# Reassignment of the PSUM banks in a graph-network residual-norm kernel, with the matching semaphore waits

A Trainium2 kernel in raw Bass, reviewed for correctness before it was run.

## The reference

~~~python
import numpy as np
import jax
import jax.numpy as jnp
def _softmax(x, axis=-1):
    return jax.nn.softmax(x, axis=axis)
def _gelu(x):
    return jax.nn.gelu(x, approximate=True)
def _silu(x):
    return jax.nn.silu(x)
def _sigmoid(x):
    return jax.nn.sigmoid(x)
def _layernorm(x, axis=-1, eps=1e-05):
    m = jnp.mean(x, axis=axis, keepdims=True)
    v = jnp.var(x, axis=axis, keepdims=True)
    return (x - m) / jnp.sqrt(v + eps)
def _scatter_add(tgt, idx, src, axis=0):
    return tgt.at[idx].add(src)
def _segment_sum(src, seg, n):
    return jax.ops.segment_sum(src, seg, n)
kernel_name = 'mk_gnn_resnorm_d1_gnn_r32_450faa'
def setup_inputs(seed: int=0):
    np.random.seed(seed)
    _w = jnp.asarray
    def _rec_inputs():
        import jax
        import jax.numpy as jnp
        _gk = jax.random.key(seed)
        x = -0.000202 + 1 * jax.random.normal(jax.random.fold_in(_gk, 1), (3125, 128), jnp.float32)
        _s = jax.random.randint(jax.random.fold_in(_gk, 2), (25000,), 0, 3125, jnp.int32)
        _d = jax.random.randint(jax.random.fold_in(_gk, 3), (25000,), 0, 3125, jnp.int32)
        _loop = jnp.arange(3125, dtype=jnp.int32)
        src = jnp.concatenate([_s, _d, _loop])
        dst = jnp.concatenate([_d, _s, _loop])
        _o = jnp.argsort(dst, stable=True)
        src = src[_o]
        dst = dst[_o]
        edge_attr_32 = -5.3897e-05 + 0.999841 * jax.random.normal(jax.random.fold_in(_gk, 12), (53125, 32), jnp.float32)
        return (x, src, dst, edge_attr_32)
    x, src, dst, edge_attr_32 = _rec_inputs()
    def _L0_gnn_setup():
        import jax, jax.numpy as jnp
        import numpy as np
        N = 50000
        E = 25000
        DN = 128
        DE = 32
        BN = 128
        H = 128
        DO = 128
        SLOPE = 0.2
        def _lrelu(x):
            return jax.nn.leaky_relu(x, SLOPE)
        key = jax.random.key(seed)
        ks = jax.random.split(key, 30)
        def w(k, i, o):
            return jax.random.normal(k, (i, o), jnp.float32) / np.float32(np.sqrt(i))
        def b(k, o):
            return jax.random.normal(k, (o,), jnp.float32) * 0.01
        node_feat = jax.random.normal(ks[0], (N, DN), jnp.float32)
        e_feat = jax.random.normal(ks[1], (E, DE), jnp.float32)
        src = jax.random.randint(ks[2], (E,), 0, N)
        dst = jax.random.randint(ks[3], (E,), 0, N)
        return {'node_feat': node_feat, 'e_feat': e_feat, 'src': src, 'dst': dst, 'We': w(ks[4], DE, BN), 'be': b(ks[5], BN), 'Ws': w(ks[6], DN, BN), 'bs': b(ks[7], BN), 'Wd': w(ks[8], DN, BN), 'bd': b(ks[9], BN), 'T1': w(ks[10], BN, BN), 'tb1': b(ks[11], BN), 'T2': w(ks[12], BN, BN), 'tb2': b(ks[13], BN), 'Wpd': w(ks[14], DN, H), 'bpd': b(ks[15], H), 'Wpe': w(ks[16], BN, H), 'bpe': b(ks[17], H), 'P1': w(ks[18], H, H), 'pb1': b(ks[19], H), 'P2': w(ks[20], H, H), 'pb2': b(ks[21], H), 'P3': w(ks[22], H, DO), 'pb3': b(ks[23], DO)}
    _L0_gnn_all = _L0_gnn_setup()
    _L0_gnn_in = {k: v for k, v in _L0_gnn_all.items() if k in ('We', 'be', 'Ws', 'bs', 'Wd', 'bd', 'T1', 'tb1', 'T2', 'tb2', 'Wpd', 'bpd', 'Wpe', 'bpe', 'P1', 'pb1', 'P2', 'pb2', 'P3', 'pb3')}
    del _L0_gnn_all
    return {'x': x, 'src': src, 'dst': dst, 'edge_attr_32': edge_attr_32, 'L0_gnn_We': _L0_gnn_in['We'], 'L0_gnn_be': _L0_gnn_in['be'], 'L0_gnn_Ws': _L0_gnn_in['Ws'], 'L0_gnn_bs': _L0_gnn_in['bs'], 'L0_gnn_Wd': _L0_gnn_in['Wd'], 'L0_gnn_bd': _L0_gnn_in['bd'], 'L0_gnn_T1': _L0_gnn_in['T1'], 'L0_gnn_tb1': _L0_gnn_in['tb1'], 'L0_gnn_T2': _L0_gnn_in['T2'], 'L0_gnn_tb2': _L0_gnn_in['tb2'], 'L0_gnn_Wpd': _L0_gnn_in['Wpd'], 'L0_gnn_bpd': _L0_gnn_in['bpd'], 'L0_gnn_Wpe': _L0_gnn_in['Wpe'], 'L0_gnn_bpe': _L0_gnn_in['bpe'], 'L0_gnn_P1': _L0_gnn_in['P1'], 'L0_gnn_pb1': _L0_gnn_in['pb1'], 'L0_gnn_P2': _L0_gnn_in['P2'], 'L0_gnn_pb2': _L0_gnn_in['pb2'], 'L0_gnn_P3': _L0_gnn_in['P3'], 'L0_gnn_pb3': _L0_gnn_in['pb3']}
def reference(x, src, dst, edge_attr_32, L0_gnn_We, L0_gnn_be, L0_gnn_Ws, L0_gnn_bs, L0_gnn_Wd, L0_gnn_bd, L0_gnn_T1, L0_gnn_tb1, L0_gnn_T2, L0_gnn_tb2, L0_gnn_Wpd, L0_gnn_bpd, L0_gnn_Wpe, L0_gnn_bpe, L0_gnn_P1, L0_gnn_pb1, L0_gnn_P2, L0_gnn_pb2, L0_gnn_P3, L0_gnn_pb3):
    import jax
    import jax.numpy as jnp
    def _L0_gnn_ref(node_feat, e_feat, src, dst, We, be, Ws, bs, Wd, bd, T1, tb1, T2, tb2, Wpd, bpd, Wpe, bpe, P1, pb1, P2, pb2, P3, pb3):
        import jax, jax.numpy as jnp
        import numpy as np
        N = 50000
        E = 25000
        DN = 128
        DE = 32
        BN = 128
        H = 128
        DO = 128
        SLOPE = 0.2
        def _lrelu(x):
            return jax.nn.leaky_relu(x, SLOPE)
        n = node_feat.shape[0]
        e_in = e_feat @ We + be + (node_feat[src] @ Ws + bs) + (node_feat[dst] @ Wd + bd)
        e_emb = _lrelu(e_in @ T1 + tb1) @ T2 + tb2
        message = jax.ops.segment_sum(e_emb, dst, num_segments=n)
        h = node_feat @ Wpd + bpd + (message @ Wpe + bpe)
        h = _lrelu(h) @ P1 + pb1
        h = _lrelu(h) @ P2 + pb2
        out = _lrelu(h) @ P3 + pb3
        return out
    x = _layernorm(x + _L0_gnn_ref(x, edge_attr_32, src, dst, L0_gnn_We, L0_gnn_be, L0_gnn_Ws, L0_gnn_bs, L0_gnn_Wd, L0_gnn_bd, L0_gnn_T1, L0_gnn_tb1, L0_gnn_T2, L0_gnn_tb2, L0_gnn_Wpd, L0_gnn_bpd, L0_gnn_Wpe, L0_gnn_bpe, L0_gnn_P1, L0_gnn_pb1, L0_gnn_P2, L0_gnn_pb2, L0_gnn_P3, L0_gnn_pb3), axis=-1)
    return x
_drawn_inputs = setup_inputs
def setup_inputs(seed=0):
    import zlib
    import numpy as np
    out = dict(_drawn_inputs(seed))
    spreads = {}
    factors = {'L0_gnn_be': 5.778,
     'L0_gnn_bs': 6.138,
     'L0_gnn_bd': 6.043,
     'L0_gnn_tb1': 7.046,
     'L0_gnn_tb2': 3.825,
     'L0_gnn_bpd': 64.0,
     'L0_gnn_bpe': 64.0,
     'L0_gnn_pb1': 54.045,
     'L0_gnn_pb2': 33.854,
     'L0_gnn_pb3': 23.27}
    for name, (base, spread) in spreads.items():
        noise = np.random.default_rng([zlib.crc32(name.encode()), seed]).standard_normal(out[name].shape)
        drawn = base * np.exp(spread * noise) if base else spread * noise
        out[name] = jnp.asarray(drawn.astype(out[name].dtype))
    for name, factor in factors.items():
        out[name] = (out[name] * factor).astype(out[name].dtype)
    return out
~~~

## The kernel before

This version failed with a data race:

~~~text
PsumBankConflict: PSUM bank conflict (core 0): DVE READ(ps_s) and the earlier PE WRITE(ps_s) both use PSUM bank 7, partitions 0-31, and nothing orders them: the earlier instruction is PE instruction #18 and engine DVE is only synchronized with PE instructions through #9. Two engines may not access one 2048-byte PSUM bank within the same 32-partition quadrant at the same time, reads included and whether or not their bytes overlap (here partitions 0-95 on PE and 0-95 on DVE): the bank is one single-ported RAM per partition and the hardware does not arbitrate. On trn2 the NEFF runs to completion and NRT reports TRAINIUM_NC_ERROR_TYPE_PSUM_COLLISION (NRT_EXEC_COMPLETED_WITH_ERR, code 1004), a colliding read can return corrupted data and a colliding Activation or DVE write is mostly dropped; measured for every pairing of a PE write, an Activation read or write and a DVE read or write in one block, clean across quadrants and across banks. Order the two with a semaphore wait, or put them on different banks. (neuron-cc's scheduler fences such pairs, in a pass concourse does not run; Tile serializes the accesses to each PSUM bank.)
Prior Instruction I-411 :  PE Matmult wait:S[xwin_in1]>=16 out=[dt.float32@ps_s_set+128:[[512, 96], [1, 128]]] in=[dt.float32@w_dst_set:[[128, 128], [1, 128]], dt.float32@xwin_set+96:[[384, 128], [1, 96]]] start_tensor_calc=True stop_tensor_calc=True tile_size=(128, 128) tile_position=(0, 0)  update:S[win_mm]++1
[cut]
~~~

~~~python
from contextlib import ExitStack
import concourse.bass as bass
from concourse import mybir
F32 = mybir.dt.float32
I32 = mybir.dt.int32
ALU = mybir.AluOpType
ACT = mybir.ActivationFunctionType
AX = mybir.AxisListType
P = 128
NODES, EDGES, EDIM = 3125, 53125, 32
TILES = 4
GROUPS = 4
GROUP = TILES * P
STEPS = -(-EDGES // (GROUPS * GROUP))
NG = STEPS * GROUPS
SHIFT = 30
WIN = 96
SLAB = GROUPS * SHIFT
SPAN = SLAB - SHIFT + WIN
LEFT = NG // 2 * SHIFT + WIN // 2 - (NG + 1) * GROUP * NODES // (2 * EDGES)
SLABS = STEPS + 1
COLS = SLABS * SLAB
SLOPE = 0.2
EPS = 1e-5
CHUNK = 512
NCH = -(-COLS // CHUNK)
assert NODES + LEFT < SHIFT * (NG - 1) + WIN and NODES + LEFT < COLS
W_NAMES = ["WsT", "WdT", "T1", "T2T", "Wpe", "Wpd", "P1", "P2", "P3"]
B_NAMES = ["be", "bs", "bd", "tb2", "bpd", "bpe", "pb1", "pb2"]
def gnn_resnorm(nc, x, xT, srcT, dstT, eT, weights, WeT, bcols, brows, out):
    with ExitStack() as ctx:
        def sb(name, shape, dt=F32):
            return ctx.enter_context(nc.sbuf_tensor(name, shape, dt))
        def psum(name, shape):
            return ctx.enter_context(nc.psum_tensor(name, shape, F32))
        def sem(name):
            return ctx.enter_context(nc.semaphore(name))
        w_sb = sb("w_sb", [P, len(W_NAMES), P])
        wet_sb = sb("wet_sb", [P, EDIM])
        bc_sb = sb("bc_sb", [P, len(B_NAMES)])
        br_sb = sb("br_sb", [1, 2, P])
        xwin = sb("xwin", [P, GROUPS, WIN])
        xslab = sb("xslab", [P, SLAB])
        dst_i = sb("dst_i", [P, NG * TILES], I32)
        dst_f = sb("dst_f", [P, NG * TILES])
        rel = sb("rel", [P, NG, TILES])
        base_f = sb("base_f", [P, NG, TILES])
        bad = sb("bad", [P, NG * TILES])
        badsum = sb("badsum", [P, 1])
        flag = sb("flag", [1, 1], I32)
        iota_f = sb("iota_f", [P, CHUNK])
        ident = sb("ident", [P, P])
        ones = sb("ones", [P, P])
        bsum = sb("bsum", [P, 2])
        hbias = sb("hbias", [P, 1])
        eps_sb = sb("eps_sb", [P, 1])
        w_src = sb("w_src", [P, P])
        w_dst = sb("w_dst", [P, P])
        w_msg = sb("w_msg", [P, P])
        c_rows = sb("c_rows", [P, P])
        deg_w = sb("deg_w", [1, P])
        idx = sb("idx", [P, 2, 2 * TILES], I32)
        xg = sb("xg", [P, GROUPS, TILES, P])
        xgt = sb("xgt", [P, 2, GROUP])
        oh = sb("oh", [P, GROUPS, TILES, WIN])
        ohsum = sb("ohsum", [P, GROUPS, WIN])
        lhs = sb("lhs", [P, GROUPS, GROUP])
        rhs = sb("rhs", [P, GROUPS, P])
        h_low = sb("h_low", [P, 2, GROUP])
        h_sb = sb("h_sb", [P, 2, GROUP])
        macc = sb("macc", [P, SPAN])
        dacc = sb("dacc", [1, SPAN])
        mslab = sb("mslab", [P, SLAB])
        dslab = sb("dslab", [1, SLAB])
        hid_in = sb("hid_in", [P, 3, SLAB])
        hid = sb("hid", [P, 3, SLAB])
        stats = sb("stats", [SLAB, 6])
        mv = sb("mv", [SLAB, 2])
        sd = sb("sd", [SLAB, 1])
        rstd = sb("rstd", [SLAB, 1])
        y_raw = sb("y_raw", [SLAB, P])
        y_sb = sb("y_sb", [SLAB, P])
        gidx = sb("gidx", [P, 2, TILES], I32)
        gdst = sb("gdst", [P, TILES])
        gpre = sb("gpre", [P, P])
        goh = sb("goh", [P, CHUNK])
        mfull = sb("mfull", [P, NCH * CHUNK])
        dfull = sb("dfull", [1, NCH * CHUNK])
        ps_x = psum("ps_x", [P, 2, GROUP])
        ps_oh = psum("ps_oh", [P, 2, GROUP])
        ps_h = psum("ps_h", [P, 2, GROUP])
        ps_m = psum("ps_m", [P, 4, P])
        ps_s = psum("ps_s", [P, 4, P])
        w_in, dst_in, b_in = sem("w_in"), sem("dst_in"), sem("b_in")
        xwin_in = [sem(f"xwin_in{g}") for g in range(GROUPS)]
        xslab_in = sem("xslab_in")
        iota_done = sem("iota_done")
        ident_zero, ident_done, ones_done = sem("ident_zero"), sem("ident_done"), sem("ones_done")
        bias_done = sem("bias_done")
        setup_mm, setup_copied = sem("setup_mm"), sem("setup_copied")
        rel_step, bad_done, flag_mm, flag_done = sem("rel_step"), sem("bad_done"), sem("flag_mm"), sem("flag_done")
        acc_clear = sem("acc_clear")
        idx_in = [sem(f"idx_in{h}") for h in range(2)]
        gathered = [sem(f"gathered{g}") for g in range(GROUPS)]
        e_in = [sem(f"e_in{g}") for g in range(GROUPS)]
        xg_turned, xg_copied = sem("xg_turned"), sem("xg_copied")
        oh_ready, ohsum_ready = sem("oh_ready"), sem("ohsum_ready")
        oh_turned, oh_copied = sem("oh_turned"), sem("oh_copied")
        win_mm, win_ready = sem("win_mm"), sem("win_ready")
        pre_done, h_scaled, h_ready = sem("pre_done"), sem("h_scaled"), sem("h_ready")
        seg_done, m_added = sem("seg_done"), sem("m_added")
        acc_moved, slab_ready = sem("acc_moved"), sem("slab_ready")
        layer_mm, layer_biased, layer_act = sem("layer_mm"), sem("layer_biased"), sem("layer_act")
        stats_done, var_done, sd_done, rstd_done = sem("stats_done"), sem("var_done"), sem("sd_done"), sem("rstd_done")
        y_ready, y_out = sem("y_ready"), sem("y_out")
        g_in, g_gath, g_turned, g_copied = sem("g_in"), sem("g_gath"), sem("g_turned"), sem("g_copied")
        g_pre, g_added, g_h = sem("g_pre"), sem("g_added"), sem("g_h")
        g_dst, g_oh, g_mm, g_acc = sem("g_dst"), sem("g_oh"), sem("g_mm"), sem("g_acc")
        g_clear = sem("g_clear")
        def W(name):
            return w_sb[:, W_NAMES.index(name), :]
        def B(name, n=1):
            k = B_NAMES.index(name)
            return bc_sb[:, k:k + n]
        def wait(eng, s, value):
            if not isinstance(value, int) or value > 0:
                eng.wait_ge(s, value)
        block = ctx.enter_context(nc.Block())
        @block.sync
        def _(sp):
            def load_idx(i, half):
                for g in (2 * half, 2 * half + 1):
                    wait(sp, gathered[g], 16 * TILES * i)
                c = (i * (GROUPS * TILES)) + half * 2 * TILES
                sp.dma_start(idx[:, half, :], srcT[:, bass.ds(c, 2 * TILES)]).then_inc(idx_in[half], 16)
            def load_xslab(s, col):
                wait(sp, layer_mm, s * 4)
                sp.dma_start(xslab[:, :], xT[:, bass.ds(col, SLAB)]).then_inc(xslab_in, 16)
            def load_group(i, g):
                n = i * GROUPS + g
                wait(sp, win_mm, n - GROUPS + 1)
                sp.dma_start(xwin[:, g, :], xT[:, bass.ds(i * SLAB + g * SHIFT, WIN)]).then_inc(xwin_in[g], 16)
                wait(sp, pre_done, n - GROUPS + 1)
                sp.dma_start(lhs[WIN:P, g, :], eT[n]).then_inc(e_in[g], 16)
            def store(s):
                sp.wait_ge(y_ready, s + 1)
                sp.dma_start(out[bass.ds(s * SLAB, SLAB), :], y_sb[:, :]).then_inc(y_out, 16)
            load_idx(0, 0)
            load_idx(0, 1)
            sp.dma_start(w_sb[:, :, :], weights).then_inc(w_in, 16)
            sp.dma_start(dst_i[:, :], dstT).then_inc(dst_in, 16)
            sp.dma_start(wet_sb[:, :], WeT).then_inc(b_in, 16)
            sp.dma_start(bc_sb[:, :], bcols).then_inc(b_in, 16)
            sp.dma_start(br_sb[:, :, :], brows).then_inc(b_in, 16)
            def step(i, first, last):
                if not first:
                    load_xslab(i - 1, (i - 1) * SLAB)
                for g in range(GROUPS):
                    load_group(i, g)
                    if g >= 2 and not last:
                        load_idx(i + 1, g - 2)
            step(0, True, False)
            with sp.Fori(1, STEPS - 1) as i:
                step(i, False, False)
                store(i - 1)
            step(STEPS - 1, False, True)
            for s in range(STEPS - 2, SLABS):
                if s >= STEPS - 1:
                    load_xslab(s, s * SLAB)
                store(s)
            sp.wait_ge(y_out, 16 * SLABS)
            sp.wait_ge(flag_done, 1)
            wrong = sp.value_load(flag[0:1, 0:1], min_val=0, max_val=EDGES)
            with sp.If(wrong > 0):
                with sp.Fori(0, NG) as n:
                    sp.wait_ge(g_mm, n * (TILES * NCH))
                    sp.wait_ge(g_dst, n)
                    sp.dma_start(gidx[:, 0, :], srcT[:, bass.ds(n * TILES, TILES)]).then_inc(g_in, 16)
                    sp.dma_start(gidx[:, 1, :], dstT[:, bass.ds(n * TILES, TILES)]).then_inc(g_in, 16)
                    sp.dma_start(lhs[WIN:P, 0, :], eT[n]).then_inc(g_in, 16)
                with sp.Fori(0, SLABS) as s:
                    load_xslab(s + SLABS, s * SLAB)
                    sp.wait_ge(y_ready, s + SLABS + 1)
                    sp.dma_start(out[bass.ds(s * SLAB, SLAB), :], y_sb[:, :]).then_inc(y_out, 16)
                sp.wait_ge(y_out, 32 * SLABS)
        @block.gpsimd
        def _(pool):
            bound, zero = pool.alloc_register("bound"), pool.alloc_register("nothing")
            pool.reg_mov(zero, 0)
            def gather(i, g):
                n = i * GROUPS + g
                wait(pool, xg_turned, n - GROUPS + 1)
                if g % 2 == 0:
                    pool.wait_ge(idx_in[g // 2], (i + 1) * 16)
                pool.reg_add(bound, zero, NODES - 1)
                for j in range(TILES):
                    col = (g % 2) * TILES + j
                    pool.indirect_dma_start(
                        out=xg[:, g, j, :], out_offset=None, in_=x[:, :],
                        in_offset=bass.IndirectOffsetOnAxis(ap=idx[:, g // 2, col:col + 1], axis=0),
                        bounds_check=bound, oob_is_err=True).then_inc(gathered[g], 16)
            pool.iota(iota_f[:, :], [[1, CHUNK]], base=0, channel_multiplier=0,
                      allow_small_or_imprecise_dtypes=True).then_inc(iota_done, 1)
            pool.iota(base_f[:, :, :], [[SHIFT, NG], [0, TILES]], base=0, channel_multiplier=0,
                      allow_small_or_imprecise_dtypes=True).then_inc(iota_done, 1)
            pool.memset(ident[:, :], 0.0).then_inc(ident_zero, 1)
            pool.wait_ge(ident_zero, 1)
            pool.affine_select(out=ident[:, :], in_=ident[:, :], compare_op=ALU.not_equal, fill=1.0,
                               base=0, pattern=[[-1, P]], channel_multiplier=1).then_inc(ident_done, 1)
            for g in range(GROUPS):
                gather(0, g)
            with pool.Fori(1, STEPS) as i:
                for g in range(GROUPS):
                    gather(i, g)
            pool.wait_ge(flag_done, 1)
            wrong = pool.value_load(flag[0:1, 0:1], min_val=0, max_val=EDGES)
            with pool.If(wrong > 0):
                with pool.Fori(0, NG) as n:
                    pool.wait_ge(g_in, (n + 1) * 48)
                    pool.wait_ge(g_turned, n * TILES)
                    pool.reg_add(bound, zero, NODES - 1)
                    for side in range(2):
                        for j in range(TILES):
                            pool.indirect_dma_start(
                                out=xg[:, side, j, :], out_offset=None, in_=x[:, :],
                                in_offset=bass.IndirectOffsetOnAxis(ap=gidx[:, side, j:j + 1], axis=0),
                                bounds_check=bound, oob_is_err=True).then_inc(g_gath, 16)
        @block.tensor
        def _(pe):
            pe.wait_ge(w_in, 16)
            pe.wait_ge(b_in, 48)
            pe.wait_ge(bias_done, 1)
            pe.wait_ge(ones_done, 1)
            pe.matmul(ps_x[:, 0, 0:P], W("WsT"), W("T1"), start=True, stop=True).then_inc(setup_mm, 1)
            pe.matmul(ps_x[:, 0, P:2 * P], W("WdT"), W("T1"), start=True, stop=True).then_inc(setup_mm, 1)
            pe.matmul(ps_x[:, 0, 2 * P:3 * P], W("T2T"), W("Wpe"), start=True, stop=True).then_inc(setup_mm, 1)
            pe.matmul(ps_x[:, 1, 0:P], bsum[:, 1:2].to_broadcast([P, P]), W("T1"), start=True, stop=False)
            pe.matmul(ps_x[:, 1, 0:P], ones[0:1, :], br_sb[0:1, 0, :], start=False, stop=True).then_inc(setup_mm, 1)
            pe.matmul(ps_x[0:1, 1, P:2 * P], B("tb2"), W("Wpe"), start=True, stop=True).then_inc(setup_mm, 1)
            pe.matmul(ps_h[WIN:P, 0, 0:P], wet_sb[:, :], W("T1"), start=True, stop=True).then_inc(setup_mm, 1)
            pe.wait_ge(bad_done, 1)
            pe.matmul(ps_m[0:1, 0, 0:1], badsum[:, :], ones[:, 0:1], start=True, stop=True).then_inc(flag_mm, 1)
            pe.wait_ge(flag_done, 1)
            pe.wait_ge(setup_copied, 9)
            pe.wait_ge(ident_done, 1)
            def window(i, g):
                n = i * GROUPS + g
                wait(pe, win_ready, n - 1)
                pe.wait_ge(xwin_in[g], (i + 1) * 16)
                pe.matmul(ps_s[0:WIN, g % 2, :], xwin[:, g, :], w_dst[:, :],
                          start=True, stop=True).then_inc(win_mm, 1)
            def turn(i, g):
                n = i * GROUPS + g
                pe.wait_ge(oh_ready, n + 1)
                wait(pe, oh_copied, n - 1)
                for j in range(TILES):
                    mm = pe.transpose(ps_oh[0:WIN, g % 2, j * P:(j + 1) * P], oh[:, g, j, :], ident[:, :])
                mm.then_inc(oh_turned, 1)
                pe.wait_ge(gathered[g], (i + 1) * (16 * TILES))
                wait(pe, xg_copied, n - 1)
                for j in range(TILES):
                    mm = pe.transpose(ps_x[:, g % 2, j * P:(j + 1) * P], xg[:, g, j, :], ident[:, :])
                mm.then_inc(xg_turned, 1)
            def pre(i, g):
                n = i * GROUPS + g
                pe.wait_ge(xg_copied, n + 1)
                pe.wait_ge(oh_copied, n + 1)
                pe.wait_ge(win_ready, n + 1)
                pe.wait_ge(e_in[g], (i + 1) * 16)
                wait(pe, h_ready, n - 1)
                for j in range(TILES):
                    c = slice(j * P, (j + 1) * P)
                    pe.matmul(ps_h[:, g % 2, c], xgt[:, g % 2, c], w_src[:, :], start=True, stop=False)
                    mm = pe.matmul(ps_h[:, g % 2, c], lhs[:, g, c], rhs[:, g, :], start=False, stop=True)
                mm.then_inc(pre_done, 1)
            def seg(i, g):
                n = i * GROUPS + g
                pe.wait_ge(h_ready, n + 1)
                pe.wait_ge(ohsum_ready, n + 1)
                wait(pe, m_added, n - 1)
                for j in range(TILES):
                    pe.matmul(ps_m[:, g % 2, 0:WIN], h_sb[:, g % 2, j * P:(j + 1) * P], oh[:, g, j, :],
                              start=(j == 0), stop=(j == TILES - 1))
                pe.matmul(ps_m[0:1, 2 + g % 2, 0:WIN], ones[:, 0:1], ohsum[:, g, :],
                          start=True, stop=True).then_inc(seg_done, 1)
            def layer(s, k):
                o = ps_s[:, 2 + k % 2, 0:SLAB]
                if k == 0:
                    pe.wait_ge(slab_ready, s + 1)
                    pe.wait_ge(xslab_in, s * 16 + 16)
                    pe.matmul(o, W("Wpd"), xslab[:, :], start=True, stop=False)
                    pe.matmul(o, w_msg[:, :], mslab[:, :], start=False, stop=False)
                    pe.matmul(o, deg_w[0:1, :], dslab[0:1, :], start=False, stop=True).then_inc(layer_mm, 1)
                elif k < 3:
                    pe.wait_ge(layer_act, s * 3 + k)
                    if k == 1:
                        wait(pe, y_ready, s)
                    pe.matmul(o, W(f"P{k}"), hid[:, k - 1, :], start=True, stop=True).then_inc(layer_mm, 1)
                else:
                    pe.wait_ge(layer_act, s * 3 + 3)
                    o = ps_s[0:SLAB, 3, :]
                    pe.matmul(o, hid[:, 2, :], W("P3"), start=True, stop=False)
                    pe.matmul(o, ones[0:1, 0:SLAB], br_sb[0:1, 1, :], start=False, stop=False)
                    pe.matmul(o, xslab[:, :], ident[:, :], start=False, stop=True).then_inc(layer_mm, 1)
            def step(i, first):
                for g in range(GROUPS):
                    window(i, g)
                    turn(i, g)
                    if g >= 2 and not first:
                        layer(i - 1, 2 * (g - 2))
                    if g >= 1:
                        pre(i, g - 1)
                    elif not first:
                        pre(i - 1, GROUPS - 1)
                    if g >= 2 and not first:
                        layer(i - 1, 2 * (g - 2) + 1)
                    if g >= 2:
                        seg(i, g - 2)
                    elif not first:
                        seg(i - 1, g + GROUPS - 2)
            step(0, True)
            with pe.Fori(1, STEPS) as i:
                step(i, False)
            pre(STEPS - 1, GROUPS - 1)
            seg(STEPS - 1, GROUPS - 2)
            seg(STEPS - 1, GROUPS - 1)
            for s in range(STEPS - 1, SLABS):
                for k in range(4):
                    layer(s, k)
            wrong = pe.value_load(flag[0:1, 0:1], min_val=0, max_val=EDGES)
            with pe.If(wrong > 0):
                with pe.Fori(0, NG) as n:
                    pe.wait_ge(g_gath, (n + 1) * (32 * TILES))
                    pe.wait_ge(g_in, (n + 1) * 48)
                    for j in range(TILES):
                        m = n * TILES + j
                        pe.wait_ge(g_copied, m)
                        pe.transpose(ps_x[:, 0, 0:P], xg[:, 0, j, :], ident[:, :])
                        pe.transpose(ps_x[:, 0, P:2 * P], xg[:, 1, j, :], ident[:, :]).then_inc(g_turned, 1)
                        pe.wait_ge(g_copied, m + 1)
                        pe.matmul(ps_h[:, 0, 0:P], xgt[:, 0, 0:P], w_src[:, :], start=True, stop=False)
                        pe.matmul(ps_h[:, 0, 0:P], xgt[:, 0, P:2 * P], w_dst[:, :], start=False, stop=False)
                        pe.matmul(ps_h[:, 0, 0:P], lhs[WIN:P, 0, j * P:(j + 1) * P], rhs[WIN:P, 0, :],
                                  start=False, stop=True).then_inc(g_pre, 1)
                        pe.wait_ge(g_h, m + 1)
                        for c in range(NCH):
                            k = m * NCH + c
                            pe.wait_ge(g_oh, k + 1)
                            pe.wait_ge(g_acc, k)
                            pe.matmul(ps_x[:, 1, :], h_sb[:, 0, 0:P], goh[:, :], start=True, stop=True)
                            pe.matmul(ps_h[0:1, 1, :], ones[:, 0:1], goh[:, :], start=True,
                                      stop=True).then_inc(g_mm, 1)
                with pe.Fori(0, SLABS) as s:
                    for k in range(4):
                        layer(s + SLABS, k)
        @block.scalar
        def _(act):
            def copy_x(i, g):
                n = i * GROUPS + g
                act.wait_ge(xg_turned, n + 1)
                wait(act, pre_done, n - 1)
                act.activation(xgt[:, g % 2, :], ps_x[:, g % 2, :], ACT.Copy).then_inc(xg_copied, 1)
            def scale(i, g):
                n = i * GROUPS + g
                act.wait_ge(pre_done, n + 1)
                wait(act, h_ready, n - 1)
                act.activation(h_low[:, g % 2, :], ps_h[:, g % 2, :], ACT.Copy, scale=SLOPE).then_inc(h_scaled, 1)
            def layer_out(s, k):
                act.wait_ge(layer_mm, s * 4 + (k + 1))
                b = [hbias[:, :], B("pb1"), B("pb2")][k]
                act.activation(hid_in[:, k, :], ps_s[:, 2 + k % 2, 0:SLAB], ACT.Identity,
                               bias=b).then_inc(layer_biased, 1)
            def deviation(s):
                act.wait_ge(var_done, s + 1)
                act.activation(sd[:, :], mv[:, 1:2], ACT.Sqrt, bias=eps_sb[0:SLAB, :]).then_inc(sd_done, 1)
            def step(i, first):
                for g in range(GROUPS):
                    copy_x(i, g)
                    if g >= 2 and not first:
                        layer_out(i - 1, 2 * (g - 2))
                    if g >= 1:
                        scale(i, g - 1)
                    elif not first:
                        scale(i - 1, GROUPS - 1)
                    if g == 2 and not first:
                        layer_out(i - 1, 1)
                if not first:
                    deviation(i - 1)
            act.wait_ge(bias_done, 3)
            step(0, True)
            with act.Fori(1, STEPS) as i:
                step(i, False)
            scale(STEPS - 1, GROUPS - 1)
            for s in range(STEPS - 1, SLABS):
                for k in range(3):
                    layer_out(s, k)
                deviation(s)
            act.wait_ge(flag_done, 1)
            wrong = act.value_load(flag[0:1, 0:1], min_val=0, max_val=EDGES)
            with act.If(wrong > 0):
                with act.Fori(0, NG * TILES) as m:
                    act.wait_ge(g_turned, m + 1)
                    act.activation(xgt[:, 0, 0:2 * P], ps_x[:, 0, 0:2 * P], ACT.Copy).then_inc(g_copied, 1)
                with act.Fori(0, SLABS) as s:
                    for k in range(3):
                        layer_out(s + SLABS, k)
                    deviation(s + SLABS)
        @block.vector
        def _(dve):
            dve.memset(ones[:, :], 1.0).then_inc(ones_done, 1)
            dve.memset(eps_sb[:, :], EPS)
            dve.memset(macc[:, :], 0.0).then_inc(acc_clear, 1)
            dve.memset(dacc[:, :], 0.0).then_inc(acc_clear, 1)
            dve.wait_ge(b_in, 48)
            dve.tensor_tensor(bsum[:, 0:1], B("be"), B("bs"), ALU.add).then_inc(setup_copied, 1)
            dve.wait_ge(setup_copied, 1)
            dve.tensor_tensor(bsum[:, 1:2], bsum[:, 0:1], B("bd"), ALU.add).then_inc(bias_done, 1)
            dve.tensor_tensor(hbias[:, :], B("bpd"), B("bpe"), ALU.add).then_inc(bias_done, 2)
            dve.wait_ge(dst_in, 16)
            dve.tensor_scalar(dst_f[:, :], dst_i[:, :], float(LEFT), None, ALU.add).then_inc(rel_step, 1)
            dve.wait_ge(rel_step, 1)
            dve.wait_ge(iota_done, 2)
            relv = rel[:, :, :].rearrange("p n j -> p (n j)")
            dve.tensor_tensor(relv, dst_f[:, :], base_f[:, :, :].rearrange("p n j -> p (n j)"),
                              ALU.subtract).then_inc(rel_step, 1)
            dve.wait_ge(rel_step, 2)
            dve.tensor_scalar(bad[:, :], relv, 0.0, None, ALU.is_lt).then_inc(rel_step, 1)
            dve.wait_ge(rel_step, 3)
            dve.scalar_tensor_tensor(out=bad[:, :], in0=relv, scalar=float(WIN - 1), in1=bad[:, :],
                                     op0=ALU.is_gt, op1=ALU.add).then_inc(rel_step, 1)
            dve.wait_ge(rel_step, 4)
            dve.tensor_reduce(badsum[:, :], bad[:, :], AX.X, ALU.add).then_inc(bad_done, 1)
            dve.wait_ge(setup_mm, 6)
            dve.tensor_copy(w_src[:, :], ps_x[:, 0, 0:P]).then_inc(setup_copied, 1)
            dve.tensor_copy(w_dst[:, :], ps_x[:, 0, P:2 * P]).then_inc(setup_copied, 1)
            dve.tensor_copy(w_msg[:, :], ps_x[:, 0, 2 * P:3 * P]).then_inc(setup_copied, 1)
            dve.tensor_copy(c_rows[:, :], ps_x[:, 1, 0:P]).then_inc(setup_copied, 1)
            dve.tensor_copy(deg_w[0:1, :], ps_x[0:1, 1, P:2 * P]).then_inc(setup_copied, 1)
            for g in range(GROUPS):
                cp = dve.tensor_copy(rhs[WIN:P, g, :], ps_h[WIN:P, 0, 0:P])
                if g < 3:
                    cp.then_inc(setup_copied, 1)
                else:
                    cp.then_inc(acc_clear, 1)
            dve.wait_ge(flag_mm, 1)
            dve.tensor_copy(flag[:, :], ps_m[0:1, 0, 0:1]).then_inc(flag_done, 1)
            dve.wait_ge(acc_clear, 3)
            dve.wait_ge(setup_copied, 9)
            def one_hot(i, g):
                n = i * GROUPS + g
                wait(dve, seg_done, n - GROUPS + 1)
                dve.tensor_tensor(
                    oh[:, g, :, :], iota_f[:, None, 0:WIN].to_broadcast([P, TILES, WIN]),
                    rel[:, bass.ds(n, 1), :].rearrange("p a j -> p (a j)")[:, :, None].to_broadcast([P, TILES, WIN]),
                    ALU.is_equal).then_inc(oh_ready, 1)
                dve.wait_ge(oh_ready, n + 1)
                dve.tensor_reduce(ohsum[:, g, :], oh[:, g, :, :].rearrange("p j w -> p w j"), AX.X,
                                  ALU.add).then_inc(ohsum_ready, 1)
            def operands(i, g):
                n = i * GROUPS + g
                dve.wait_ge(win_mm, n + 1)
                wait(dve, pre_done, n - GROUPS + 1)
                dve.tensor_tensor(rhs[0:WIN, g, :], ps_s[0:WIN, g % 2, :], c_rows[0:WIN, :],
                                  ALU.add).then_inc(win_ready, 1)
                dve.wait_ge(oh_turned, n + 1)
                dve.tensor_copy(lhs[0:WIN, g, :], ps_oh[0:WIN, g % 2, :]).then_inc(oh_copied, 1)
            def hidden(i, g):
                n = i * GROUPS + g
                dve.wait_ge(h_scaled, n + 1)
                wait(dve, seg_done, n - 1)
                dve.tensor_tensor(h_sb[:, g % 2, :], ps_h[:, g % 2, :], h_low[:, g % 2, :], ALU.max).then_inc(h_ready, 1)
            def layer_out(s, k):
                dve.wait_ge(layer_biased, s * 3 + (k + 1))
                dve.scalar_tensor_tensor(out=hid[:, k, :], in0=hid_in[:, k, :], scalar=SLOPE, in1=hid_in[:, k, :],
                                         op0=ALU.mult, op1=ALU.max).then_inc(layer_act, 1)
            def add_sums(i, g, moves):
                n = i * GROUPS + g
                dve.wait_ge(seg_done, n + 1)
                wait(dve, acc_moved, moves)
                wait(dve, m_added, n)
                o = g * SHIFT
                dve.tensor_tensor(macc[:, o:o + WIN], macc[:, o:o + WIN], ps_m[:, g % 2, 0:WIN], ALU.add)
                dve.tensor_tensor(dacc[:, o:o + WIN], dacc[:, o:o + WIN], ps_m[0:1, 2 + g % 2, 0:WIN],
                                  ALU.add).then_inc(m_added, 1)
            def close_slab(s):
                dve.wait_ge(m_added, (s + 1) * GROUPS)
                wait(dve, layer_mm, s * 4)
                dve.tensor_copy(mslab[:, :], macc[:, 0:SLAB])
                dve.tensor_copy(dslab[:, :], dacc[:, 0:SLAB]).then_inc(slab_ready, 1)
                dve.tensor_copy(macc[:, 0:SPAN - SLAB], macc[:, SLAB:SPAN])
                dve.tensor_copy(dacc[:, 0:SPAN - SLAB], dacc[:, SLAB:SPAN])
                dve.memset(macc[:, SPAN - SLAB:SPAN], 0.0)
                dve.memset(dacc[:, SPAN - SLAB:SPAN], 0.0).then_inc(acc_moved, 1)
            def normalize(s):
                y = ps_s[0:SLAB, 3, :]
                dve.wait_ge(layer_mm, s * 4 + 4)
                dve.bn_stats(stats[:, :], y).then_inc(stats_done, 1)
                dve.wait_ge(stats_done, s + 1)
                dve.tensor_copy(y_raw[:, :], y)
                dve.bn_aggr(mv[:, :], stats[:, :]).then_inc(var_done, 1)
                dve.wait_ge(sd_done, s + 1)
                dve.reciprocal(rstd[:, :], sd[:, :]).then_inc(rstd_done, 1)
                dve.wait_ge(rstd_done, s + 1)
                wait(dve, y_out, s * 16)
                dve.tensor_scalar(y_sb[:, :], y_raw[:, :], mv[:, 0:1], rstd[:, 0:1], ALU.subtract,
                                  ALU.mult).then_inc(y_ready, 1)
            def step(i, first):
                for g in range(GROUPS):
                    one_hot(i, g)
                    operands(i, g)
                    if g >= 2 and not first:
                        layer_out(i - 1, 2 * (g - 2))
                    if g >= 1:
                        hidden(i, g - 1)
                    elif not first:
                        hidden(i - 1, GROUPS - 1)
                    if g == 2 and not first:
                        layer_out(i - 1, 1)
                    if g >= 2:
                        add_sums(i, g - 2, i)
                    elif not first:
                        add_sums(i - 1, g + GROUPS - 2, i - 1)
                    if g == 1 and not first:
                        close_slab(i - 1)
                if not first:
                    normalize(i - 1)
            step(0, True)
            with dve.Fori(1, STEPS) as i:
                step(i, False)
            hidden(STEPS - 1, GROUPS - 1)
            for g in (GROUPS - 2, GROUPS - 1):
                add_sums(STEPS - 1, g, STEPS - 1)
            close_slab(STEPS - 1)
            for k in range(3):
                layer_out(STEPS - 1, k)
            normalize(STEPS - 1)
            dve.wait_ge(acc_moved, STEPS)
            dve.wait_ge(layer_mm, 4 * (STEPS - 1) + 1)
            dve.tensor_copy(mslab[:, :], macc[:, 0:SLAB])
            dve.tensor_copy(dslab[:, :], dacc[:, 0:SLAB]).then_inc(slab_ready, 1)
            for k in range(3):
                layer_out(STEPS, k)
            normalize(STEPS)
            wrong = dve.value_load(flag[0:1, 0:1], min_val=0, max_val=EDGES)
            with dve.If(wrong > 0):
                dve.memset(mfull[:, :], 0.0).then_inc(g_clear, 1)
                dve.memset(dfull[:, :], 0.0).then_inc(g_clear, 1)
                dve.wait_ge(g_clear, 2)
                with dve.Fori(0, NG) as n:
                    dve.wait_ge(g_mm, n * (TILES * NCH))
                    dve.tensor_copy(gdst[:, :], dst_f[:, bass.ds(n * TILES, TILES)]).then_inc(g_dst, 1)
                    dve.wait_ge(g_dst, n + 1)
                    for j in range(TILES):
                        m = n * TILES + j
                        dve.wait_ge(g_pre, m + 1)
                        dve.tensor_tensor(gpre[:, :], ps_h[:, 0, 0:P], c_rows[:, :], ALU.add).then_inc(g_added, 1)
                        dve.wait_ge(g_added, m + 1)
                        dve.wait_ge(g_mm, m * NCH)
                        dve.scalar_tensor_tensor(out=h_sb[:, 0, 0:P], in0=gpre[:, :], scalar=SLOPE, in1=gpre[:, :],
                                                 op0=ALU.mult, op1=ALU.max).then_inc(g_h, 1)
                        for c in range(NCH):
                            k = m * NCH + c
                            dve.wait_ge(g_mm, k)
                            dve.tensor_scalar(goh[:, :], iota_f[:, :], float(CHUNK * c), gdst[:, j:j + 1],
                                              ALU.add, ALU.is_equal).then_inc(g_oh, 1)
                            dve.wait_ge(g_mm, k + 1)
                            dve.wait_ge(g_acc, k)
                            s = slice(c * CHUNK, (c + 1) * CHUNK)
                            dve.tensor_tensor(mfull[:, s], mfull[:, s], ps_x[:, 1, :], ALU.add)
                            dve.tensor_tensor(dfull[:, s], dfull[:, s], ps_h[0:1, 1, :], ALU.add).then_inc(g_acc, 1)
                dve.wait_ge(g_acc, NG * TILES * NCH)
                with dve.Fori(0, SLABS) as s:
                    dve.wait_ge(layer_mm, (s + SLABS) * 4)
                    dve.tensor_copy(mslab[:, :], mfull[:, bass.ds(s * SLAB, SLAB)])
                    dve.tensor_copy(dslab[:, :], dfull[:, bass.ds(s * SLAB, SLAB)]).then_inc(slab_ready, 1)
                    for k in range(3):
                        layer_out(s + SLABS, k)
                    normalize(s + SLABS)
def kernel(**inputs):
    import numpy as np
    import concourse.bacc as bacc
    from concourse.bass_utils import run_bass_kernel_spmd as run
    a = {k.replace("L0_gnn_", ""): np.ascontiguousarray(v) for k, v in inputs.items()}
    padded = NG * GROUP
    def edges(v, fill):
        full = np.full((padded,) + v.shape[1:], fill, v.dtype)
        full[:EDGES] = v
        return full.reshape((NG, P, TILES) + v.shape[1:])
    xT = np.zeros((P, COLS), a["x"].dtype)
    xT[:, LEFT:LEFT + NODES] = a["x"].T
    a["WsT"], a["WdT"], a["T2T"] = a["Ws"].T, a["Wd"].T, a["T2"].T
    arrays = {
        "x": a["x"],
        "xT": xT,
        "srcT": edges(a["src"], 0).transpose(1, 0, 2).reshape(P, -1),
        "dstT": edges(a["dst"], NODES).transpose(1, 0, 2).reshape(P, -1),
        "eT": edges(a["edge_attr_32"], 0).transpose(0, 3, 2, 1).reshape(NG, EDIM, GROUP),
        "weights": np.stack([a[k] for k in W_NAMES], axis=1),
        "WeT": a["We"].T,
        "bcols": np.stack([a[k] for k in B_NAMES], axis=1),
        "brows": np.stack([a["tb1"], a["pb3"]])[None],
    }
    nc = bacc.Bacc("TRN2", target_bir_lowering=False, num_devices=1)
    feed, args = {}, []
    for name, v in arrays.items():
        feed[f"in_{name}"] = np.ascontiguousarray(v)
        args.append(nc.dram_tensor(f"in_{name}", v.shape, mybir.dt.from_np(v.dtype), kind="ExternalInput").ap())
    args.append(nc.dram_tensor("out_rows", (COLS, P), F32, kind="ExternalOutput").ap())
    gnn_resnorm(nc, *args)
    r = run(nc, [feed], core_ids=[0])
    return r.results[0]["out_rows"][LEFT:LEFT + NODES]
~~~

## The change

The kernel processes the sorted edges in groups of 512. It builds edge messages with one-hot windows, sums them per node, and runs the node MLP, residual and layer norm slab by slab. The change lays the eight PSUM banks out again so that each bank serves one producer and consumer stream: window products, one-hot transposes, segment sums and the layer chain now each own one bank. Where a bank is no longer double-buffered, the PE wait is raised so that it refills the bank only after the previous contents have been read.

~~~diff
--- before.py
+++ after.py
@@ -86,12 +86,13 @@
         goh = sb("goh", [P, CHUNK])
         mfull = sb("mfull", [P, NCH * CHUNK])
         dfull = sb("dfull", [1, NCH * CHUNK])
         ps_x = psum("ps_x", [P, 2, GROUP])
-        ps_oh = psum("ps_oh", [P, 2, GROUP])
+        ps_oh = psum("ps_oh", [P, GROUP])
         ps_h = psum("ps_h", [P, 2, GROUP])
-        ps_m = psum("ps_m", [P, 4, P])
-        ps_s = psum("ps_s", [P, 4, P])
+        ps_m = psum("ps_m", [P, 2, GROUP // 2])
+        ps_w = psum("ps_w", [P, GROUP])
+        ps_l = psum("ps_l", [P, GROUP])
         w_in, dst_in, b_in = sem("w_in"), sem("dst_in"), sem("b_in")
         xwin_in = [sem(f"xwin_in{g}") for g in range(GROUPS)]
         xslab_in = sem("xslab_in")
         iota_done = sem("iota_done")
@@ -244,18 +245,18 @@
             pe.wait_ge(setup_copied, 9)
             pe.wait_ge(ident_done, 1)
             def window(i, g):
                 n = i * GROUPS + g
-                wait(pe, win_ready, n - 1)
+                wait(pe, win_ready, n)
                 pe.wait_ge(xwin_in[g], (i + 1) * 16)
-                pe.matmul(ps_s[0:WIN, g % 2, :], xwin[:, g, :], w_dst[:, :],
+                pe.matmul(ps_w[0:WIN, 0:P], xwin[:, g, :], w_dst[:, :],
                           start=True, stop=True).then_inc(win_mm, 1)
             def turn(i, g):
                 n = i * GROUPS + g
                 pe.wait_ge(oh_ready, n + 1)
-                wait(pe, oh_copied, n - 1)
+                wait(pe, oh_copied, n)
                 for j in range(TILES):
-                    mm = pe.transpose(ps_oh[0:WIN, g % 2, j * P:(j + 1) * P], oh[:, g, j, :], ident[:, :])
+                    mm = pe.transpose(ps_oh[0:WIN, j * P:(j + 1) * P], oh[:, g, j, :], ident[:, :])
                 mm.then_inc(oh_turned, 1)
                 pe.wait_ge(gathered[g], (i + 1) * (16 * TILES))
                 wait(pe, xg_copied, n - 1)
                 for j in range(TILES):
@@ -276,30 +277,29 @@
             def seg(i, g):
                 n = i * GROUPS + g
                 pe.wait_ge(h_ready, n + 1)
                 pe.wait_ge(ohsum_ready, n + 1)
-                wait(pe, m_added, n - 1)
+                wait(pe, m_added, n)
                 for j in range(TILES):
-                    pe.matmul(ps_m[:, g % 2, 0:WIN], h_sb[:, g % 2, j * P:(j + 1) * P], oh[:, g, j, :],
+                    pe.matmul(ps_m[:, 0, 0:WIN], h_sb[:, g % 2, j * P:(j + 1) * P], oh[:, g, j, :],
                               start=(j == 0), stop=(j == TILES - 1))
-                pe.matmul(ps_m[0:1, 2 + g % 2, 0:WIN], ones[:, 0:1], ohsum[:, g, :],
+                pe.matmul(ps_m[0:1, 1, 0:WIN], ones[:, 0:1], ohsum[:, g, :],
                           start=True, stop=True).then_inc(seg_done, 1)
             def layer(s, k):
-                o = ps_s[:, 2 + k % 2, 0:SLAB]
+                o = ps_l[:, 0:SLAB]
                 if k == 0:
+                    wait(pe, y_ready, s)
                     pe.wait_ge(slab_ready, s + 1)
                     pe.wait_ge(xslab_in, s * 16 + 16)
                     pe.matmul(o, W("Wpd"), xslab[:, :], start=True, stop=False)
                     pe.matmul(o, w_msg[:, :], mslab[:, :], start=False, stop=False)
                     pe.matmul(o, deg_w[0:1, :], dslab[0:1, :], start=False, stop=True).then_inc(layer_mm, 1)
                 elif k < 3:
                     pe.wait_ge(layer_act, s * 3 + k)
-                    if k == 1:
-                        wait(pe, y_ready, s)
                     pe.matmul(o, W(f"P{k}"), hid[:, k - 1, :], start=True, stop=True).then_inc(layer_mm, 1)
                 else:
                     pe.wait_ge(layer_act, s * 3 + 3)
-                    o = ps_s[0:SLAB, 3, :]
+                    o = ps_l[0:SLAB, 0:P]
                     pe.matmul(o, hid[:, 2, :], W("P3"), start=True, stop=False)
                     pe.matmul(o, ones[0:1, 0:SLAB], br_sb[0:1, 1, :], start=False, stop=False)
                     pe.matmul(o, xslab[:, :], ident[:, :], start=False, stop=True).then_inc(layer_mm, 1)
             def step(i, first):
@@ -367,9 +367,9 @@
                 act.activation(h_low[:, g % 2, :], ps_h[:, g % 2, :], ACT.Copy, scale=SLOPE).then_inc(h_scaled, 1)
             def layer_out(s, k):
                 act.wait_ge(layer_mm, s * 4 + (k + 1))
                 b = [hbias[:, :], B("pb1"), B("pb2")][k]
-                act.activation(hid_in[:, k, :], ps_s[:, 2 + k % 2, 0:SLAB], ACT.Identity,
+                act.activation(hid_in[:, k, :], ps_l[:, 0:SLAB], ACT.Identity,
                                bias=b).then_inc(layer_biased, 1)
             def deviation(s):
                 act.wait_ge(var_done, s + 1)
                 act.activation(sd[:, :], mv[:, 1:2], ACT.Sqrt, bias=eps_sb[0:SLAB, :]).then_inc(sd_done, 1)
@@ -459,12 +459,12 @@
             def operands(i, g):
                 n = i * GROUPS + g
                 dve.wait_ge(win_mm, n + 1)
                 wait(dve, pre_done, n - GROUPS + 1)
-                dve.tensor_tensor(rhs[0:WIN, g, :], ps_s[0:WIN, g % 2, :], c_rows[0:WIN, :],
+                dve.tensor_tensor(rhs[0:WIN, g, :], ps_w[0:WIN, 0:P], c_rows[0:WIN, :],
                                   ALU.add).then_inc(win_ready, 1)
                 dve.wait_ge(oh_turned, n + 1)
-                dve.tensor_copy(lhs[0:WIN, g, :], ps_oh[0:WIN, g % 2, :]).then_inc(oh_copied, 1)
+                dve.tensor_copy(lhs[0:WIN, g, :], ps_oh[0:WIN, :]).then_inc(oh_copied, 1)
             def hidden(i, g):
                 n = i * GROUPS + g
                 dve.wait_ge(h_scaled, n + 1)
                 wait(dve, seg_done, n - 1)
@@ -478,10 +478,10 @@
                 dve.wait_ge(seg_done, n + 1)
                 wait(dve, acc_moved, moves)
                 wait(dve, m_added, n)
                 o = g * SHIFT
-                dve.tensor_tensor(macc[:, o:o + WIN], macc[:, o:o + WIN], ps_m[:, g % 2, 0:WIN], ALU.add)
-                dve.tensor_tensor(dacc[:, o:o + WIN], dacc[:, o:o + WIN], ps_m[0:1, 2 + g % 2, 0:WIN],
+                dve.tensor_tensor(macc[:, o:o + WIN], macc[:, o:o + WIN], ps_m[:, 0, 0:WIN], ALU.add)
+                dve.tensor_tensor(dacc[:, o:o + WIN], dacc[:, o:o + WIN], ps_m[0:1, 1, 0:WIN],
                                   ALU.add).then_inc(m_added, 1)
             def close_slab(s):
                 dve.wait_ge(m_added, (s + 1) * GROUPS)
                 wait(dve, layer_mm, s * 4)
@@ -491,9 +491,9 @@
                 dve.tensor_copy(dacc[:, 0:SPAN - SLAB], dacc[:, SLAB:SPAN])
                 dve.memset(macc[:, SPAN - SLAB:SPAN], 0.0)
                 dve.memset(dacc[:, SPAN - SLAB:SPAN], 0.0).then_inc(acc_moved, 1)
             def normalize(s):
-                y = ps_s[0:SLAB, 3, :]
+                y = ps_l[0:SLAB, 0:P]
                 dve.wait_ge(layer_mm, s * 4 + 4)
                 dve.bn_stats(stats[:, :], y).then_inc(stats_done, 1)
                 dve.wait_ge(stats_done, s + 1)
                 dve.tensor_copy(y_raw[:, :], y)
~~~

## The check

The check is the build for the chip, then a run in the instruction-level simulator with its race detector on. The run must end, and the outputs must be finite and agree with the reference within bounds. The ways it can end:

A. it passes
B. a data race: two accesses to the same memory (SBUF, PSUM or DRAM) that nothing orders, a PSUM bank conflict among them
C. a semaphore race: a wait that different increments can meet, or an increment or clear that is not ordered with a wait and can change what the wait sees
D. deadlock or hang: instructions wait on each other for ever, whether the build finds the cycle, the simulator stops, or the run times out
E. NaN or inf turns up in an output or on the way
F. wrong values: finite, but they differ from the reference by more than the check allows
G. a read of memory that was never written or still holds another tile's data, or an access out of bounds
H. the build refuses the kernel: no space, an operand or instruction that the hardware rules do not allow, or a check of the builder such as low-precision accumulation
I. the chip stops the program with an error

## The review, before the run

**PSUM budget.** `ps_x` takes 2 banks, `ps_oh` 1, `ps_h` 2, and `ps_m`, `ps_w` and `ps_l` 1 each. That is 8 of 8, each tile a whole number of 2 KiB banks.

**Bank ordering, group n = 4i+g.**
- `ps_w`: PE writes after `wait(pe, win_ready, n)`, so read n-1 is over. DVE reads after `win_mm >= n+1`. This closes the reported conflict.
- `ps_oh`: `wait(pe, oh_copied, n)` against `oh_turned >= n+1`. Safe.
- `ps_m`: `wait(pe, m_added, n)`. `m_added` rides on the second DVE add, after both reads. The degree matmul's `start=True` clears bits in quadrant 0 of this bank, but the message group has already stopped and its data stay.
- `ps_l`: layer 0 has `wait(pe, y_ready, s)`, so both reads in `normalize(s-1)` are over. Layers 1 to 3 wait `layer_act`, which DVE raises after `layer_biased`, which follows the ACT read.
- `ps_x` and `ps_h` keep two banks. Copy n-2 and hidden n-2 are awaited through `xg_copied >= n-1` and `h_ready >= n-1`. ACT's read of `ps_h` precedes DVE's through `h_scaled`.
- Setup reads of `ps_x`, `ps_h` and `ps_m` end before `flag_done`, which PE awaits. `setup_copied` reaches 1+5+3 = 9. The fourth `rhs` copy counts on `acc_clear`, but it precedes the flag copy on DVE.

**Deadlock, since the waits are tighter.** PE slot n runs window n, turn n, pre n-1, seg n-2. DVE slot n runs one_hot n, operands n, hidden n-1, add_sums n-2.
- Window n and turn n need operands n-1, which is in the earlier DVE slot.
- Seg n-2 needs hidden n-2 and add_sums n-3, both in DVE slot n-1.
- Layer (i-1,0) needs `y_ready >= i-1`, set at the end of DVE step i-1. Window (i,1) already needs DVE to be past that point.
- Layer (i-1,1) needs DVE's layer_out 0 at g=2. That needs turn (i,2) and ACT's first layer_out, both available.
- Layer 3 at g=3 needs layer_out 2, which follows operands (i,3) and so turn (i,3).

No cycle found.

**SP and Pool.**
- `load_group(i,3)` needs pre (i-1,3), which PE runs in slot (i,0) with data already requested.
- `store(i-1)` comes after all loads of step i.
- Index loads run for steps 1 to 25 and wait until both gathers of that half are complete.
- Stores number 24+3 = 27, matching `16 * SLABS`.
- `slab_ready` reaches 26+1 = 27. The tail layers on PE, ACT and DVE all cover s = 25 and 26.

**SBUF reuse.**
- `oh` and `ohsum` wait for seg n-4; `rhs` and both halves of `lhs` wait for pre n-4.
- `h_sb` waits for seg n-2, `h_low` for hidden n-2, and `xgt` for pre n-2.
- `xslab` waits `layer_mm >= 4s`, and `y_sb` waits `y_out >= 16s`.
- `hid` and `hid_in` are ordered by the layer chain.
- `y_raw` is written before `bn_aggr`, so `var_done` then `sd_done` orders its later read.

**Semaphores.** Compute counters each have one incrementing engine. Per-slot DMA counters are raised again only after the previous wait was consumed; `b_in` waits for all 48.

**Least trusted place.** `close_slab` reads `macc[:, 0:SLAB]`, then overwrites `macc[:, 0:66]` and clears 66:186 with no wait. These are reads followed by writes on the one in-order DVE queue. The copy's ranges 120:186 and 0:66 are disjoint, and the later read-after-write is guarded by `acc_moved`.

**Windows and fallback.** LEFT = 1608-1581 = 27. Mid-array rel spans about 33 to 63, with about 32 nodes of margin on each side. The cumulative-degree drift has a standard deviation near 6.6 nodes, so `flag` should be 0 and the fallback is skipped. Padding edges have rel 62 and land in column 3152, outside the returned rows.

**Bounds and numerics.** The last window ends at 3186, inside 3240 columns. Edge order p*4+j agrees across `srcT`, `dstT` and `eT`. Folding T1 and Wpe into the weights, with degree times tb2 added, matches the reference in fp32. Padded rows stay finite because of the biases and eps.

Chances: A 0.81, B 0.07, C 0.02, D 0.03, E 0.01, F 0.03, G 0.01, H 0.01, I 0.01.

Forecast: A

## The result

The version failed with a data race.

~~~text
RaceCondition: Single-core race (core 0)
WRITE(macc) without proper synchronization with prior op READ(macc) which is DVE instruction #60, but this WRITE is only synchronized with DVE instructions through #59.
Prior Instruction I-1358 : DVE TensorCopy wait:S[layer_mm]>=R[DVE_tmp_1311] out=[dt.float32@mslab_set:[[120, 128], [1, 120]]] in=[dt.float32@macc_set:[[186, 128], [1, 120]]] 
Current Instruction I-1360 : DVE TensorCopy out=[dt.float32@macc_set:[[186, 128], [1, 66]]] in=[dt.float32@macc_set+120:[[186, 128], [1, 66]]] 
~~~

## The repair

A later version passed the same check. Against the failing version:

~~~diff
--- before.py
+++ after.py
@@ -476,7 +476,7 @@
             def add_sums(i, g, moves):
                 n = i * GROUPS + g
                 dve.wait_ge(seg_done, n + 1)
-                wait(dve, acc_moved, moves)
+                wait(dve, acc_moved, moves * 2)
                 wait(dve, m_added, n)
                 o = g * SHIFT
                 dve.tensor_tensor(macc[:, o:o + WIN], macc[:, o:o + WIN], ps_m[:, 0, 0:WIN], ALU.add)
@@ -487,8 +487,10 @@
                 wait(dve, layer_mm, s * 4)
                 dve.tensor_copy(mslab[:, :], macc[:, 0:SLAB])
                 dve.tensor_copy(dslab[:, :], dacc[:, 0:SLAB]).then_inc(slab_ready, 1)
+                dve.wait_ge(slab_ready, s + 1)
                 dve.tensor_copy(macc[:, 0:SPAN - SLAB], macc[:, SLAB:SPAN])
-                dve.tensor_copy(dacc[:, 0:SPAN - SLAB], dacc[:, SLAB:SPAN])
+                dve.tensor_copy(dacc[:, 0:SPAN - SLAB], dacc[:, SLAB:SPAN]).then_inc(acc_moved, 1)
+                dve.wait_ge(acc_moved, s * 2 + 1)
                 dve.memset(macc[:, SPAN - SLAB:SPAN], 0.0)
                 dve.memset(dacc[:, SPAN - SLAB:SPAN], 0.0).then_inc(acc_moved, 1)
             def normalize(s):
@@ -534,7 +536,7 @@
             for k in range(3):
                 layer_out(STEPS - 1, k)
             normalize(STEPS - 1)
-            dve.wait_ge(acc_moved, STEPS)
+            dve.wait_ge(acc_moved, 2 * STEPS)
             dve.wait_ge(layer_mm, 4 * (STEPS - 1) + 1)
             dve.tensor_copy(mslab[:, :], macc[:, 0:SLAB])
             dve.tensor_copy(dslab[:, :], dacc[:, 0:SLAB]).then_inc(slab_ready, 1)
~~~

## Which parts matter

Each of these was run through the same check:

- only the part of the repair at lines 479 to 479 (from `wait(dve, acc_moved, moves)`) of the failing version: failed with a data race, as before
- only the part of the repair at lines 490 to 491 (from `dve.tensor_copy(macc[:, 0:SPAN - SLAB], macc[:, SLAB:SPAN])`) of the failing version: passed the check
- only the part of the repair at lines 537 to 537 (from `dve.wait_ge(acc_moved, STEPS)`) of the failing version: failed with a data race, as before

## Why

**The fault.** It lies in `close_slab`, whose lines the diff left as they were:

`dve.tensor_copy(mslab[:, :], macc[:, 0:SLAB])`
`dve.tensor_copy(dslab[:, :], dacc[:, 0:SLAB]).then_inc(slab_ready, 1)`
`dve.tensor_copy(macc[:, 0:SPAN - SLAB], macc[:, SLAB:SPAN])`

The first copy reads `macc` columns 0 to 119. SPAN is 120 - 30 + 96 = 186, so the third line writes columns 0 to 65. That is a write after a read on 66 shared columns, and no wait stands between the two.

**The count.** Counting VectorE data instructions from 1 gives the following:
- Setup ends with the `flag` copy at #22.
- `step(0, True)` takes #23 to #45.
- In the loop trip i = 1, g = 0 takes #46 to #52.
- In g = 1, `one_hot` is #53-54, `operands` #55-56, `hidden` #57, `add_sums(0, 3)` #58-59.
- `close_slab(0)` then opens with the `mslab` copy, #60.

The last wait that covers VectorE's own work is `dve.wait_ge(m_added, (s + 1) * GROUPS)`. For s = 0 it asks for 4, and the fourth increment is on #59. The `layer_mm` wait concerns PE. So the write at #62 is known to follow #59 and nothing later, exactly as the message says. The fault shows on the first trip that closes a slab.

**Why it appears now.** The previous version has the same lines. Its run stopped at a PSUM conflict with PE instruction #18, which hid whatever came later. The new bank layout is not involved: the message names `macc`, and the passing version keeps that layout.

**The repair.** The run of lines 490 to 491 alone passed, so the cure is there.
- `dve.wait_ge(slab_ready, s + 1)` removes the reported race. `slab_ready` is raised by the `dslab` copy, #61, which follows #60. Once it reaches 1, the checker counts VectorE as synchronized through #61, and the write at #62 is ordered.
- The new `.then_inc(acc_moved, 1)` with `dve.wait_ge(acc_moved, s * 2 + 1)` treats the next pair of the same kind. The move reads columns 120 to 185, and `dve.memset(macc[:, SPAN - SLAB:SPAN], 0.0)` writes 66 to 185. By the same rule that pair would be reported next. The two waits were not run separately.

These are real semaphore orderings, not a way around the check.

**The lines that do not matter.** The edits at 479 and 537 each failed alone, with the race as before. They only rescale waits because `acc_moved` now rises by two per slab. With 490 to 491 alone, `wait(dve, acc_moved, moves)` is weaker. At i = 1 it asks for 1, a value reached before the memsets finish.

The check still passed. A likely reason is `dve.wait_ge(oh_ready, n + 1)` in `one_hot(1, 2)`. It stands between the memsets and the next `add_sums`, and its producer comes after the memsets. In the tail, the waits in `layer_out` and `normalize` stand in the same way. The rescaled values keep the waits' original meaning.

Line 479 without the second increment would ask for 2 where only 1 is ever posted by then, a hang on VectorE. That was not reached, because #62 comes earlier.

**Not settled.** Whether the failing version's output values would have been right is not shown.

## On a chip

Not shown. The Trainium skill, "VectorE: DVE Perf Modes", measures stale data for an unguarded read after write between consecutive Vector ops, and reports that one intervening op removed it. Here the hazard is a write after a read with the `dslab` copy in between, so that measurement does not cover it, and nothing shown demonstrates harm on silicon.

## The review in hindsight

The review reached the right place and closed it wrongly. It called `close_slab` the least trusted code and said it overwrites and clears "with no wait". It then accepted it with "These are reads followed by writes on the one in-order DVE queue."

That step assumed that queue order counts as ordering for a write after a read. The previous failure text already counted synchronization by waits ("only synchronized with PE instructions through #9"), and the review did not ask whether the same rule holds within one engine.

The follow-up, "The copy's ranges 120:186 and 0:66 are disjoint", compared the move with itself. Among the pairs that mattered were the first copy's read of 0:120 against the move's write of 0:66, and the move's read of 120:186 against the memset of 66:186.

"the later read-after-write is guarded by `acc_moved`" covers only what follows the block. Asking which wait last covers VectorE's own work before the move gives `m_added`, raised before the `mslab` copy. The 0.07 for B was far too low for a spot with no wait in it.

## What to carry to other kernels

For this race detector, in-order issue on VectorE does not order a write after an earlier read of the same bytes; a wait or an explicit drain must stand between them, for example a wait on an increment raised by that read or by a data instruction of the same engine after it. An intervening instruction without a wait did not count here: the `dslab` copy stood between the two. For every copy-out, shift and clear of one accumulator, list the column ranges pairwise and find the wait between each pair. When a version failed early, unchanged code after the failing point was not checked by that run, so review it as if it were new.
